# A change to a kernel

A Trainium2 kernel in raw Bass for eight cores. Each change is traced through the code before it is run; then its result is given, and at the end why.

## The inputs

The reference program's inputs, by name, type and shape, before any split over the cores:

~~~text
L0_attn_x: float32 [16, 2048, 1024]
L0_attn_W_r: float32 [1024, 1024]
L0_attn_W_k: float32 [1024, 1024]
L0_attn_W_v: float32 [1024, 1024]
L0_attn_W_w: float32 [1024, 1024]
L0_attn_W_o: float32 [1024, 1024]
L0_attn_u: float32 [16, 64]
L0_attn_tm_r: float32 [1024]
L0_attn_tm_k: float32 [1024]
L0_attn_tm_v: float32 [1024]
L0_attn_tm_w: float32 [1024]
L0_attn_ln_w: float32 [64]
L0_attn_ln_b: float32 [64]
L0_ffn_w_gate: float32 [4096, 1024]
L0_ffn_w_up: float32 [4096, 1024]
L0_ffn_w_down: float32 [1024, 4096]
~~~

## The kernel

This version passes the check below. Parts that the changes do not touch are left out, as marked.

~~~python
import contextlib
import numpy as np
import ml_dtypes
import concourse.bass as bass
import concourse.mybir as mybir
from concourse.bass_utils import run_bass_kernel_spmd
F32 = mybir.dt.float32
F16 = mybir.dt.float16
BF16 = mybir.dt.bfloat16
F8 = mybir.dt.float8e4
AF = mybir.ActivationFunctionType
ALU = mybir.AluOpType
AX = mybir.AxisListType
BQ, T, D, H, DH = 2, 2048, 1024, 16, 64
FF = 4096
NT = 16
SEQ = 8
NG = 32
EPS = 1e-5
RND = 1536.0
# ... lines 21 to 32 left out
def build():
    nc = bass.Bass("TRN2", target_bir_lowering=False, dynamic_dma_scratch_size=2048)
    ext = lambda n, s, d=F32: nc.dram_tensor(n, s, d, kind="ExternalInput").ap()
    scr = lambda n, s, d: nc.dram_tensor(n, s, d, kind="Internal").ap()
    x_h = ext("x", [BQ * T, D])
    wf_h = {k: ext("w%st" % k, [D, D]) for k in "wrkvo"}
    wg_h, wu_h, wd_h = ext("wgt", [D, FF]), ext("wut", [D, FF]), ext("wdt", [FF, D])
    cf_h = ext("cf", [128, 306])
    cb_h = ext("cb", [128, 322], BF16)
    out_h = nc.dram_tensor("out", [BQ * T, D], F32, kind="ExternalOutput").ap()
    g8_h, u8_h, d8_h = scr("g8", [D, FF], F8), scr("u8", [D, FF], F8), scr("d8", [FF, D], F8)
    x1_h = scr("x1", [BQ * T, D], F32)
    es = contextlib.ExitStack()
    with es:
        def alloc(stack, name, shape, d):
            return stack.enter_context(nc.sbuf_tensor(name, shape, d))
        S = lambda name: es.enter_context(nc.semaphore(name))
        cf = alloc(es, "cf_s", [128, 306], F32)
        cb = alloc(es, "cb_s", [128, 322], BF16)
        wsc = alloc(es, "wsc", [128, 16], F32)
# ... lines 53 to 58 left out
        with contextlib.ExitStack() as ea:
# ... lines 60 to 71 left out
            q8 = [A("q8_%d" % i, [128, 1024], F8) for i in range(2)]
# ... lines 73 to 86 left out
            on = A("on", [128, 8, 256], BF16)
            xr = [A("xres%d" % i, [128, 1024], F32) for i in range(2)]
            bS = A("bS", [128, 32], F32)
            hinv = A("hinv", [128, 32], F32)
            ftr = A("ftr", [128, 8, 4], F32)
            bst = A("bst", [128, 2, 12], F32)
            mv = A("mv", [128, 2, 2], F32)
            rsd = A("rsd", [128, 2], F32)
            nb = A("nb", [128, 2], F32)
            vsum = A("vsum", [128, 2, 16], F32)
        with contextlib.ExitStack() as eb:
            B = lambda n, s, d: alloc(eb, n, s, d)
# ... lines 99 to 107 stand in the diff
            mv2 = B("mv2", [128, 2], F32)
            rs2 = B("rs2", [128, 2], F32)
            nb2 = B("nb2", [128, 2], F32)
            hmx = B("hmx", [128, 4], F32)
            dqg = B("dqg", [128, 2], F32)
# ... lines 113 to 124 stand in the diff
        q_c = [S("q_const%d" % i) for i in range(2)]
        q_W = {k: S("q_W" + k) for k in "wrko"}
        q_stg = [S("q_stg%d" % i) for i in range(NSTG)]
        q_xin = [S("q_xin%d" % i) for i in range(2)]
        q_T = [S("q_T%d" % i) for i in range(2)]
        q_ktT = [S("q_ktT%d" % i) for i in range(2)]
        q_xres = [S("q_xres%d" % i) for i in range(2)]
# ... lines 132 to 139 stand in the diff
        v_lnst, v_nb, v_col, v_mix, v_kt, v_ak, v_b, v_st, v_mask, v_t1, v_on, v_x1 = [
            S("v_" + k) for k in ("lnst", "nb", "col", "mix", "kt", "ak", "b", "st", "mask",
                                  "t1", "on", "x1")]
        v_wv, v_abs, v_acc, v_thr, v_q8 = [S("v_" + k) for k in ("wv", "abs", "acc", "thr", "q8")]
        v_vb, v_rw, s_rw = [S(k) for k in ("v_vb", "v_rw", "s_rw")]
        p_w, p_r, p_args, p_k, p_b, p_v, p_o, p_sc, p_kv, p_far, p_av, p_var, p_wsum = [
            S("p_" + k) for k in ("w", "r", "args", "k", "b", "v", "o", "sc", "kv", "far",
# ... lines 147 to 156 stand in the diff
            j, r = i // 32, i % 32
            return rows(wd_h, r) if j == 2 else block((wg_h, wu_h)[j], r)
# ... lines 159 to 164 stand in the diff
            return mixb[(4 * m + MIXI[kind]) % 3]
        def wide(w):
            return w.rearrange("(k p) o -> p k o", p=128)
        def sum_range(n):
            a = sum(SUM_TILES[:max(n, 0)])
            return range(a, a + (SUM_TILES[n] if 0 <= n < Q0 else 0))
        def qnt_count(n):
            return QNT_TILES[n - Q0] if Q0 <= n < Q0 + len(QNT_TILES) else 0
        blk = es.enter_context(nc.Block())
        @blk.sync
        def _(sy):
            for i, (dst, src) in enumerate(((cf, cf_h), (cb, cb_h))):
                sy.dma_start(out=dst[:], in_=src).then_inc(q_c[i], 16)
            def load_x(m):
                for g in range(2):
                    if m >= 1:
                        sy.wait_ge(s_xln, 2 * (m - 1) + g + 1)
                    sy.dma_start(out=xin[g][:], in_=rows(x_h, 2 * m + g)).then_inc(q_xin[g], 16)
            def turn_x(m):
                sy.wait_ge(v_col, m + 1)
                for g in range(2):
                    sy.wait_ge(s_xln, 2 * m + g + 1)
                    sy.dma_start_transpose(out=xT[:, :, 16 + 128 * g:144 + 128 * g],
                                           in_=xln[g][:]).then_inc(q_T[g], 16)
            def turn_kt(m):
                for h in range(2):
                    sy.wait_ge(v_kt, 4 * m + 2 * h + 2)
                    if m >= 1:
                        sy.wait_ge(p_kv, 4 * m)
                    sy.dma_start_transpose(
# ... lines 195 to 197 left out
            def load_xres(n):
                for g in range(2):
                    if n >= 1:
                        sy.wait_ge(q_x1st[g], 16 * n)
                    sy.dma_start(out=xr[g][:], in_=rows(x_h, 2 * n + g)).then_inc(q_xres[g], 16)
            def store_x1(n):
                for g in range(2):
                    sy.wait_ge(v_x1, 4 * n + 2 * g + 2)
                    sy.dma_start(out=rows(x1_h, 2 * n + g), in_=xr[g][:]).then_inc(q_x1st[g], 16)
            def load_gate_up():
                for i in range(2):
                    sy.wait_ge(q_q8[i], 16 * 32)
                sy.wait_ge(p_w, 4 * NT)
                sy.wait_ge(p_r, 4 * NT)
                sy.dma_start(out=wg[:], in_=wide(g8_h)).then_inc(q_w8[0], 16)
                sy.wait_ge(p_k, 4 * NT)
                sy.wait_ge(p_v, 4 * NT)
                sy.dma_start(out=wu[:], in_=wide(u8_h)).then_inc(q_w8[1], 16)
# ... lines 216 to 223 stand in the diff
            def tr_h(g):
                sy.wait_ge(v_hqb, g + 1)
                if g >= 2:
                    sy.wait_ge(p_up, 8 * (g - 1))
# ... lines 228 to 236 stand in the diff
            turn_x(1)
            load_x(2)
            turn_kt(0)
            for n in range(NT):
                if n + 3 < NT:
                    load_x(n + 3)
                load_xres(n)
                if n + 2 < NT:
                    turn_x(n + 2)
                if n + 1 < NT:
                    turn_kt(n + 1)
                if n == NT - 2:
                    load_gate_up()
                if n == NT - 1:
                    load_down()
                    tr_h(0)
                    tr_h(1)
# ... lines 254 to 279 stand in the diff
                gp.dma_start(out=stg[j % NSTG][:], in_=src).then_inc(q_stg[j % NSTG], 16)
            def sum_free(i):
                if i < 0:
                    gp.wait_ge(v_wv, 8 + i + 1)
                elif i % 2:
                    gp.wait_ge(v_abs, i // 2 + 1)
                else:
                    gp.wait_ge(s_abs, i // 2 + 1)
            def refill(i):
                if i + NSTG < NCHUNK:
                    gp.wait_ge(v_q8, i + 1)
                    stage(8 + NCHUNK + i + NSTG, chunk_src(i + NSTG))
            def put(i):
                gp.wait_ge(v_q8, i + 1)
                gp.dma_start(out=chunk_dst(i), in_=q8[i % 2][:]).then_inc(q_q8[i % 2], 16)
            gp.dma_start(out=W["w"][:], in_=wide(wf_h["w"])).then_inc(q_W["w"], 16)
            gp.dma_start(out=W["r"][:], in_=wide(wf_h["r"])).then_inc(q_W["r"], 16)
            for c in range(NSTG):
                stage(c, rows(wf_h["v"], c))
            gp.dma_start(out=W["k"][:], in_=wide(wf_h["k"])).then_inc(q_W["k"], 16)
            for c in range(NSTG, 8):
                gp.wait_ge(v_wv, c - NSTG + 1)
                stage(c, rows(wf_h["v"], c))
            gp.dma_start(out=W["o"][:], in_=wide(wf_h["o"])).then_inc(q_W["o"], 16)
            for n in range(NT):
                for i in sum_range(n):
                    sum_free(i - NSTG)
                    stage(8 + i, chunk_src(i))
                if n == Q0:
                    for i in range(NSTG):
                        sum_free(NCHUNK - NSTG + i)
                        stage(8 + NCHUNK + i, chunk_src(i))
                a = sum(QNT_TILES[:max(n - Q0, 0)])
                for i in range(a, a + qnt_count(n)):
                    if i >= LAG:
                        put(i - LAG)
                        refill(i - LAG)
                if n + 1 == Q0 + len(QNT_TILES):
# ... lines 318 to 323 stand in the diff
            def sum_chunk(n):
                i = sums[0]
                if i in sum_range(n):
                    sc.wait_ge(q_stg[(8 + i) % NSTG], 16 * ((8 + i) // NSTG + 1))
                    sc.activation(stg[(8 + i) % NSTG][:], stg[(8 + i) % NSTG][:], AF.Abs,
                                  accum_out=acc[:, i:i + 1]).then_inc(s_abs, 1)
                    sums[0] += 2
            def q_chunk(n):
                if qn[1] >= qnt_count(n):
                    return
                i = qn[0]
                j = 8 + NCHUNK + i
# ... lines 336 to 338 left out
                sc.activation(stg[j % NSTG][:], stg[j % NSTG][:], AF.Identity, bias=big_c,
                              scale=wsc[:, i // 32:i // 32 + 1]).then_inc(s_rw, 1)
                qn[0] += 1
                qn[1] += 1
            def ln_rstd(m):
                sc.wait_ge(v_lnst, m + 1)
                sc.activation(rsd[:], mv[:, :, 1], AF.Ln, bias=eps_c)
                sc.drain()
                sc.activation(rsd[:], rsd[:], AF.Exp, scale=-0.5).then_inc(s_lnr, 1)
            def ln_apply(m):
                sc.wait_ge(v_nb, m + 1)
                for g in range(2):
                    if m >= 1:
                        sc.wait_ge(q_T[g], 16 * m)
                    sc.activation(xln[g][:], xin[g][:], AF.Identity, bias=nb[:, g:g + 1],
                                  scale=rsd[:, g:g + 1]).then_inc(s_xln, 1)
            def w_evac(m, u):
                g, hf = u // 2, u % 2
# ... lines 357 to 359 left out
                sc.activation(lp[:, g, hf * 512:(hf + 1) * 512], bank(U_BANK[u]), AF.Exp, scale=-1.0
                              ).then_inc(s_w, 1)
                if hf:
                    sc.drain()
                    sc.activation(lp[:, g, :], lp[:, g, :], AF.Ln, bias=c4_c, scale=C4
                                  ).then_inc(s_l, 1)
            def r_evac(m, u):
# ... lines 367 to 369 left out
                sc.activation(rr[m % 2][:, 2 * u:2 * u + 2, :].rearrange("p a b -> p (a b)"),
                              bank(U_BANK[u]), AF.Exp, scale=-1.0).then_inc(s_re, 1)
            def r_fin(m, h):
                r = rr[m % 2][:, 4 * h:4 * h + 4, :].rearrange("p a b -> p (a b)")
                sc.drain()
                sc.activation(r, r, AF.Ln, bias=one_c)
                sc.drain()
                sc.activation(r, r, AF.Exp, scale=-1.0).then_inc(s_rr, 1)
            def decay(m, rc):
# ... lines 379 to 382 left out
                a = bank(2 + rc % 2)[:, 0:260].rearrange("p (c t) -> p c t", t=65)
# ... lines 384 to 388 left out
            def ek(m, p):
                sc.wait_ge(p_k, 4 * m + p + 1)
                for h in range(2):
                    sc.activation(ekb[p % 2][:, h * 256:(h + 1) * 256],
                                  bank(4 + p % 2)[:, h * 256:(h + 1) * 256], AF.Exp,
                                  bias=up[:, 2 * p + h:2 * p + h + 1]).then_inc(s_ek, 1)
            def v_evac(m, u):
                g, hf = u // 2, u % 2
# ... lines 397 to 400 left out
                sc.activation(vv[:, g, hf * 512:(hf + 1) * 512], bank(u % 2), AF.Copy
                              ).then_inc(s_v, 1)
            def square(n, c):
# ... lines 404 to 406 left out
                sc.activation(osq[c % 2][:], bank(6 + c % 2), AF.Square).then_inc(s_sq, 1)
            def rs(n, c):
# ... lines 409 to 412 left out
                sc.activation(rstd[:], bank(5), AF.Ln, bias=eps_c, scale=1.0 / DH)
                sc.drain()
                sc.activation(rstd[:], rstd[:], AF.Exp, scale=-0.5).then_inc(s_rstd, 1)
            def unit(m, i):
                if m < NT:
                    if i < 4:
                        w_evac(m, i)
                    else:
                        r_evac(m, i - 4)
                    if i == 5:
                        r_fin(m, 0)
            def ln2(g):
                sc.wait_ge(v_st2, g + 1)
                sc.activation(rs2[:, 0:1], mv2[:, 1:2], AF.Ln, bias=eps_c)
                sc.drain()
# ... lines 428 to 434 stand in the diff
                    unit(n + 1, 2 * c)
                    if c >= 1:
                        rs(n, c - 1)
                    square(n, c)
                    unit(n + 1, 2 * c + 1)
                    if c < 3:
                        sum_chunk(n)
                    if n == NT - 1:
                        (ln2, h_apply)[c % 2](c // 2)
                    if c >= 1:
                        q_chunk(n)
                rs(n, 3)
            def part_b(n):
                m = n + 1
                if m < NT:
# ... lines 450 to 465 left out
                    if m + 2 < NT:
# ... lines 467 to 476 left out
                unit(0, i)
            ln_rstd(1)
            ln_apply(1)
            part_b(-1)
            for n in range(NT):
                part_a(n)
                part_b(n)
            def silu(g, fc):
                k = 8 * g + fc
                sc.wait_ge(p_gate, k + 1)
                if k >= 2:
# ... lines 488 to 503 stand in the diff
            sums = [1]
            def sum_chunk(n):
                i = sums[0]
                if i in sum_range(n):
                    v.wait_ge(q_stg[(8 + i) % NSTG], 16 * ((8 + i) // NSTG + 1))
                    v.tensor_reduce(acc[:, i:i + 1], stg[(8 + i) % NSTG][:], axis=AX.X, op=ALU.add,
                                    apply_absolute_value=True).then_inc(v_abs, 1)
                    sums[0] += 2
            def q_chunk(n, last=False):
                if not last:
                    sum_chunk(n)
# ... lines 515 to 526 left out
            def q_end(i):
# ... lines 528 to 530 left out
                v.tensor_scalar(q8[i % 2][:], stg[(8 + NCHUNK + i) % NSTG][:], -BIG, None, ALU.add,
                                saturate=False).then_inc(v_q8, 1)
            def center_v():
                for c in range(8):
# ... lines 535 to 537 left out
                    v.drain()
                    v.scalar_tensor_tensor(W["v"][:, c, :].rearrange("p (h j) -> p h j", j=64),
                                           vsum[:, c % 2, :].unsqueeze(2).broadcast_to((128, 16, 64)),
                                           -1.0 / 64, w3, ALU.mult, ALU.add).then_inc(v_wv, 1)
            def w_total():
                v.wait_ge(s_abs, NCHUNK // 2)
                v.drain()
                v.reduce_sum(wsc[:, 12:15], acc[:].rearrange("p (j c) -> p j c", j=3), axis=AX.X
                             ).then_inc(v_acc, 1)
            def w_scales():
                v.wait_ge(p_wsum, 1)
                v.tensor_scalar(wsc[:, 9:12], ps[:, 7 * 512:7 * 512 + 3], 1.0 / (FF * D), 1e-5,
                                ALU.mult, ALU.max)
                v.drain()
                v.reciprocal(wsc[:, 0:3], wsc[:, 9:12])
                v.tensor_scalar(wsc[:, 6:9], wsc[:, 9:12], 1.0 / 127.0, None, ALU.mult)
                v.drain()
                v.engine_nop().then_inc(v_thr, 1)
            def ln_stats(m):
                for g in range(2):
                    v.wait_ge(q_xin[g], 16 * (m + 1))
                    for hf in range(2):
                        v.bn_stats(bst[:, g, 6 * hf:6 * hf + 6], xin[g][:, 512 * hf:512 * (hf + 1)])
                v.drain()
                v.bn_aggr(mv[:, 0, :], bst[:, 0, :])
                v.bn_aggr(mv[:, 1, :], bst[:, 1, :])
                v.drain()
                v.engine_nop().then_inc(v_lnst, 1)
            def ln_nb(m):
# ... lines 567 to 569 left out
                v.scalar_tensor_tensor(nb[:], mv[:, :, 0], -1.0, rsd[:], ALU.mult, ALU.mult
# ... lines 571 to 576 left out
            def delta(m):
# ... lines 578 to 580 left out
                v.drain()
            def mix(kind, m, a, b):
# ... lines 583 to 587 left out
                for dc in range(a, b):
                    v.scalar_tensor_tensor(dst[:, dc, :], dx[:, dc, :],
                                           tm[:, i * 8 + dc:i * 8 + dc + 1],
                                           xT[:, dc, 15:271], ALU.mult, ALU.add
                                           ).then_inc(v_mix, 1)
            def ak_pair(m, p):
# ... lines 594 to 606 left out
                v.tensor_mul(flat(kt).rearrange("p (a b) -> p a b", b=64),
                             bank(4 + p % 2).rearrange("p (a b) -> p a b", b=64),
# ... lines 609 to 613 left out
            def factors():
                h3 = hinv[:].rearrange("p (a b) -> p a b", b=4)
                v.drain()
                v.tensor_mul(ftr[:, :, 1:4], h3[:, :, 0:3], h3[:, :, 1:4])
                v.tensor_copy(ftr[:, :, 0:1], h3[:, :, 0:1])
                v.drain()
            def b_copy(m):
# ... lines 621 to 623 left out
                v.tensor_copy(bS[:], bank(6)[:, 0:32]).then_inc(v_b, 1)
            def times_b(m):
# ... lines 626 to 628 left out
                for g in range(2):
                    v.wait_ge(s_v, 4 * m + 2 * g + 2)
                    v.tensor_tensor(
# ... lines 632 to 634 left out
                        ALU.mult).then_inc(v_vb, 1)
            def by_head(t):
                return t.rearrange("p (a b) -> p a b", a=8)
            def state(n, c):
# ... lines 639 to 648 left out
                elif c < 4:
# ... lines 650 to 652 left out
                    v.tensor_mul(by_head(st[c % 2][:]), by_head(bank(4)),
                                 ftr[:, :, c:c + 1].broadcast_to((128, 8, 64))).then_inc(v_st, 1)
                else:
                    v.wait_ge(p_kv, k)
                    v.tensor_mul(by_head(st32[:]), by_head(bank(4)),
                                 hinv[:].rearrange("p (a b) -> p a b", b=4)[:, :, 3:4]
                                 .broadcast_to((128, 8, 64))).then_inc(v_st, 1)
            def mask(n, g):
# ... lines 661 to 663 left out
                v.tensor_mul(sf[g][:].rearrange("p (h t) -> p h t", t=64),
                             bank(2, 2).rearrange("p (h t) -> p h t", t=64),
                             mstr.unsqueeze(1).broadcast_to((128, 16, 64))).then_inc(v_mask, 1)
            def norm1(n, c):
# ... lines 668 to 670 left out
                v.scalar_tensor_tensor(tt[:], bank(6 + c % 2), lnw, rstd[:], ALU.mult, ALU.mult
                                       ).then_inc(v_t1, 1)
            def norm2(n, c):
                if c == 0 and n >= 1:
                    v.wait_ge(p_o, 4 * n)
                v.wait_ge(v_t1, 4 * n + c + 1)
                v.scalar_tensor_tensor(on[:, :, c * 64:(c + 1) * 64], by_head(tt[:]), lnb,
                                       rr[n % 2][:, :, c * 64:(c + 1) * 64], ALU.add, ALU.mult
                                       ).then_inc(v_on, 1)
            def o_add(n, u):
                g, hf = u // 2, u % 2
                v.wait_ge(p_o, 4 * n + u + 1)
                if hf == 0:
                    v.wait_ge(q_xres[g], 16 * (n + 1))
# ... lines 685 to 693 stand in the diff
                v.wait_ge(s_ln2, g + 1)
                v.scalar_tensor_tensor(nb2[:, 0:1], mv2[:, 0:1], -1.0, rs2[:, 1:2], ALU.mult,
                                       ALU.mult).then_inc(v_nb2, 1)
            def h_quant(g):
                i = g % 2
                v.wait_ge(s_h, g + 1)
                v.reduce_max(hmx[:, 0:1], hh[:], axis=AX.X, apply_absolute_value=True)
                v.drain()
                v.tensor_scalar_max(hmx[:, 1:2], hmx[:, 0:1], 1e-5)
                v.drain()
                v.reciprocal(hmx[:, 2:3], hmx[:, 1:2])
                v.tensor_mul(dqg[:, i:i + 1], hmx[:, 1:2], wsc[:, 6:7])
                v.tensor_mul(dqu[:, i:i + 1], hmx[:, 1:2], wsc[:, 7:8])
# ... lines 707 to 717 stand in the diff
                    w_total()
                for c in range(4):
                    state(n, c + 1)
                    kind, a = "kkvv"[c], 4 * (c % 2)
                    if m < NT:
                        mix(kind, m, a, a + 4)
                    if n == Q0 and c == 0:
                        w_scales()
                    if c >= 1:
                        q_chunk(n)
                        norm1(n, c - 1)
                        norm2(n, c - 1)
                    if n == NT - 1:
                        if c == 2:
                            h_quant(0)
                        if c == 0:
                            v.wait_ge(v_q8, NCHUNK)
                        if c % 2 == 0:
                            stats2(c // 2)
                        else:
                            nbias2(c // 2)
                if m + 1 < NT:
                    v.drain()
                    column(m + 1)
            def part_b(n):
                m = n + 1
                if m < NT:
# ... lines 745 to 748 left out
                if n == NT - 1:
                    h_quant(1)
                if m < NT:
# ... lines 752 to 762 left out
                    if m + 2 < NT:
                        ln_stats(m + 2)
                    q_chunk(n)
                    if m + 1 < NT:
# ... lines 767 to 769 left out
                    if m + 2 < NT:
                        ln_nb(m + 2)
                if n >= 0:
                    if m < NT:
                        mask(m, 1)
                    for u in range(4):
                        o_add(n, u)
                        if m + 1 < NT:
# ... lines 778 to 780 left out
                elif m + 1 < NT:
# ... lines 782 to 798 left out
            v.drain()
# ... lines 800 to 803 left out
            for n in range(NT):
                part_a(n)
                part_b(n)
            def prod(g, fc):
                k = 8 * g + fc
                v.wait_ge(p_up, k + 1)
                v.wait_ge(s_sil, k + 1)
                dst = gu[g % 2][:, fc * 512:(fc + 1) * 512]
                v.scalar_tensor_tensor(dst, bank(2 + fc % 2), dqu[:, g % 2:g % 2 + 1],
                                       sil[fc % 2][:], ALU.mult, ALU.mult).then_inc(v_gu, 1)
                v.drain()
                v.reduce_max(gmx[:, fc:fc + 1], dst, axis=AX.X, apply_absolute_value=True)
            def g_quant(g):
                v.drain()
                v.reduce_max(gsc[:, 0:1], gmx[:], axis=AX.X)
                v.drain()
# ... lines 820 to 857 stand in the diff
                t.wait_ge(q_c[i], 16)
            def w_unit(m, u):
                g, hf = u // 2, u % 2
                if u == 0:
                    t.wait_ge(v_mix, 32 * m + 8)
                    if m == 0:
                        t.wait_ge(q_W["w"], 16)
                if u < 2 and m >= 1:
                    t.wait_ge(v_mask, 2 * m)
                if u >= 2 and m >= 2:
                    t.wait_ge(v_x1, 4 * (m - 2) + u - 1)
                elif u >= 2 and m == 1:
                    t.wait_ge(s_v, u + 1)
                a = mixbuf("w", m)
                for kc in range(8):
                    i = t.matmul(bank(U_BANK[u]), a[:, kc, g * 128:(g + 1) * 128],
                                 W["w"][:, kc, hf * 512:(hf + 1) * 512],
                                 start=(kc == 0), stop=(kc == 7))
                i.then_inc(p_w, 1)
            def r_unit(m, u):
# ... lines 878 to 883 left out
                for h in range(2):
                    rc = 2 * u + h
                    for kc in range(8):
                        i = t.matmul(bank(U_BANK[u])[:, h * 256:(h + 1) * 256],
                                     W["r"][:, kc, rc * 128:(rc + 1) * 128], a[:, kc, :],
                                     start=(kc == 0), stop=(kc == 7))
                i.then_inc(p_r, 1)
            def unit(m, i):
                if m < NT:
# ... lines 893 to 896 left out
            def args(m, rc):
# ... lines 898 to 903 left out
                for g in range(2):
                    i = t.matmul(bank(2 + rc % 2)[:, g * 130:(g + 1) * 130],
                                 lp[:, g, rc * 128:(rc + 1) * 128], cmat, start=True, stop=True)
                i.then_inc(p_args, 1)
            def k_pair(m, p):
# ... lines 909 to 914 left out
                elif p == 1:
# ... lines 916 to 921 left out
                for h in range(2):
                    rc = 2 * p + h
                    for kc in range(8):
                        i = t.matmul(bank(4 + p % 2)[:, h * 256:(h + 1) * 256],
                                     W["k"][:, kc, rc * 128:(rc + 1) * 128], a[:, kc, :],
                                     start=(kc == 0), stop=(kc == 7))
                i.then_inc(p_k, 1)
            def b_pair(m, p):
# ... lines 930 to 932 left out
                for h in range(2):
                    for g in range(2):
                        c = 16 * g + 2 * (2 * p + h)
                        i = t.matmul(bank(6)[:, c:c + 2], re[p % 2][:, h, g * 128:(g + 1) * 128],
                                     hsel, start=True, stop=True)
                i.then_inc(p_b, 1)
            def v_unit(m, u):
                g, hf = u // 2, u % 2
# ... lines 941 to 949 left out
                for kc in range(8):
                    i = t.matmul(bank(u % 2), a[:, kc, g * 128:(g + 1) * 128],
                                 W["v"][:, kc, hf * 512:(hf + 1) * 512],
                                 start=(kc == 0), stop=(kc == 7))
                i.then_inc(p_v, 1)
            def o_unit(n, u):
                g, hf = u // 2, u % 2
                if n == 0 and u == 0:
                    t.wait_ge(q_W["o"], 16)
                if hf == 0:
                    t.wait_ge(v_on, 4 * n + 2 * g + 2)
                if u < 2 and n + 1 < NT:
                    t.wait_ge(s_v, 4 * (n + 1) + u + 3)
                elif u < 2:
                    t.wait_ge(v_x1, 4 * (n - 1) + u + 1)
                if u == 2:
                    t.wait_ge(s_rstd, 4 * n + 4)
                    if n + 1 < NT:
                        t.wait_ge(v_ak, 4 * (n + 1) + 4)
                for kc in range(8):
                    i = t.matmul(bank(O_BANK[u]), on[:, kc, g * 128:(g + 1) * 128],
                                 W["o"][:, kc, hf * 512:(hf + 1) * 512],
                                 start=(kc == 0), stop=(kc == 7))
# ... lines 973 to 975 left out
            def front(n, g):
# ... lines 977 to 981 left out
                for rc in range(8):
                    for hp in (0, 64):
                        for rb in (0, 64):
                            tok = slice(128 * g + rb, 128 * g + rb + 64)
# ... lines 986 to 989 left out
            def kv(n, c):
# ... lines 991 to 996 left out
                t.matmul(bank(4), ident, st[c % 2][:], start=True, stop=False)
# ... lines 998 to 1004 left out
            def av(n, c):
                g, rb = c // 2, 64 * (c % 2)
                tok = slice(c * 64, (c + 1) * 64)
# ... lines 1008 to 1011 left out
                elif c >= 2:
                    t.wait_ge(v_t1, 4 * n + c - 1)
                elif n >= 1:
                    t.wait_ge(v_x1, 4 * n)
# ... lines 1016 to 1023 left out
                def within(hp, rc):
                    h = slice((2 * rc + hp // 64) * 64, (2 * rc + hp // 64 + 1) * 64)
# ... lines 1026 to 1041 left out
            def var(n, c):
                t.wait_ge(s_sq, 4 * n + c + 1)
                if c == 0 and n >= 1:
                    t.wait_ge(v_x1, 4 * (n - 1) + 3)
                if c >= 1:
                    t.wait_ge(s_rstd, 4 * n + c)
                t.matmul(bank(5), bones, osq[c % 2][:], start=True, stop=True).then_inc(p_var, 1)
            def w_sums():
                t.wait_ge(v_acc, 1)
                t.wait_ge(v_x1, 4 * Q0)
                t.matmul(ps[:, 7 * 512:7 * 512 + 3], ones, wsc[:, 12:15], start=True, stop=True
# ... lines 1053 to 1064 left out
            def part_b(n):
                m = n + 1
                if m < NT:
# ... lines 1068 to 1084 left out
                if n >= 0:
                    for u in range(4):
                        o_unit(n, u)
                        if u == 1 and m < NT:
# ... lines 1089 to 1094 left out
            for n in range(NT):
                part_a(n)
                part_b(n)
            def gate_up(g, fc):
                k = 8 * g + fc
                if fc == 0:
                    t.wait_ge(q_hT, 16 * (g + 1))
                if k >= 2:
                    t.wait_ge(v_gu, k - 1)
                for b, w, done in ((fc % 2, wg, p_gate), (2 + fc % 2, wu, p_up)):
                    for kc in range(8):
                        i = t.matmul(bank(b), hqT[g % 2][:, kc, :],
# ... lines 1107 to 1133 stand in the diff
    x = f("L0_attn_x")
    cf = np.zeros((128, 306), np.float32)
    cf[:, 0:128] = 1.0
    s = np.arange(128)[:, None]
    for j in range(2):
        t = np.arange(65)[None, :]
        cf[:, 128 + 65 * j:193 + 65 * j] = (s // 64 == j) * np.where(s % 64 >= t, 0.5, -0.5)
    for m, k in enumerate(["tm_w", "tm_r", "tm_k", "tm_v"]):
        cf[:, 258 + 8 * m:266 + 8 * m] = f("L0_attn_" + k).reshape(8, 128).T
    cf[:, 290:298] = f("L0_attn_u").reshape(8, 128).T
    cf[:, 298] = np.tile(f("L0_attn_ln_w"), 2)
    cf[:, 299] = np.tile(f("L0_attn_ln_b"), 2)
# ... lines 1146 to 1166 left out
~~~

## The check

Each version is built for the chip and then run in the instruction-level simulator with its race detector on. The run must end, and the outputs must be finite and agree with the reference within bounds. A version can fail by a data race, a semaphore race, a deadlock, NaN or inf, wrong values, a read of memory that it has not written, or a refusal by the build. The simulator fills memory that was never written with NaN and refuses most reads of bytes that still belong to an earlier tile.

## Change 1, to the kernel above

~~~diff
--- before.py
+++ after.py
@@ -99,9 +99,9 @@
             wg = B("wg_s", [128, 8, FF], F8)
             wu = B("wu_s", [128, 8, FF], F8)
             wd = B("wd_s", [128, 32, D], F8)
-            x1 = [B("x1_%d" % i, [128, 1024], F32) for i in range(4)]
+            xh = [B("xh%d" % i, [128, 1024], F32) for i in range(2)]
+            xf = [B("xf%d" % i, [128, 1024], F32) for i in range(2)]
             hh = B("hh", [128, 1024], F32)
-            hq = B("hq", [128, 1024], F16)
             hqb = B("hqb", [128, 1024], BF16)
             hqT = [B("hqT%d" % i, [128, 8, 128], BF16) for i in range(2)]
             bst2 = B("bst2", [128, 12], F32)
@@ -113,12 +113,14 @@
             dqu = B("dqu", [128, 2], F32)
             gmx = B("gmx", [128, 8], F32)
             gsc = B("gsc", [128, 8], F32)
-            dqd = B("dqd", [128, 2], F32)
+            dqd = B("dqd", [128, 4], F32)
+            ndq = B("ndq", [128, 4], F32)
+            sil = [B("sil%d" % i, [128, 512], F32) for i in range(2)]
             gu = [B("gu%d" % i, [128, FF], F32) for i in range(2)]
-            gq = B("gq", [128, FF], F16)
             gqb = B("gqb", [128, FF], BF16)
-            gqT = B("gqT", [128, 32, 128], BF16)
-            sil = [B("sil%d" % i, [128, 512], F32) for i in range(2)]
+            gqT = B("gqT", [128, 2, 32, 128], BF16)
+            gs = B("gs", [128, 3, 16, 128], BF16)
+            ws = B("ws", [128, 3, 16, 512], F8)
         ps = es.enter_context(nc.psum_tensor("ps", [128, 4096], F32))
         def bank(b, k=1):
             return ps[:, b * 512:(b + k) * 512]
@@ -132,8 +134,9 @@
         q_x1st = [S("q_x1st%d" % i) for i in range(2)]
         q_q8 = [S("q_q8%d" % i) for i in range(2)]
         q_w8 = [S("q_w8%s" % i) for i in "gud"]
-        q_x1 = [S("q_x1_%d" % i) for i in range(4)]
-        q_out = [S("q_out%d" % i) for i in range(4)]
+        q_xh = [S("q_xh%d" % i) for i in range(2)]
+        q_xf = [S("q_xf%d" % i) for i in range(2)]
+        q_out = [S("q_out%d" % i) for i in range(2)]
         s_lnr, s_xln, s_w, s_l, s_re, s_rr, s_E, s_ek, s_v, s_sq, s_rstd, s_abs = [
             S("s_" + k) for k in ("lnr", "xln", "w", "l", "re", "rr", "E", "ek", "v", "sq",
                                   "rstd", "abs")]
@@ -147,10 +150,11 @@
                                   "av", "var", "wsum")]
         p_of = {"w": p_w, "r": p_r, "k": p_k, "v": p_v}
         (s_ln2, s_h, s_sil) = [S("s_" + k) for k in ("ln2", "h", "sil")]
-        v_st2, v_nb2, v_gu, v_out = [S("v_" + k) for k in ("st2", "nb2", "gu", "out")]
+        v_st2, v_nb2, v_gu = [S("v_" + k) for k in ("st2", "nb2", "gu")]
         p_gate, p_up, p_dn = [S("p_" + k) for k in ("gate", "up", "dn")]
+        v_gs, v_ws, v_dn, g_ws = S("v_gs"), S("v_ws"), S("v_dn"), S("g_ws")
         v_gqb, v_hqb = S("v_gqb"), S("v_hqb")
-        q_gT, q_hT = S("q_gT"), S("q_hT")
+        q_gT, q_hT = [S("q_gT%d" % i) for i in range(2)], S("q_hT")
         def block(h, i):
             return h[(i // 4) * 128:(i // 4 + 1) * 128, (i % 4) * 1024:(i % 4 + 1) * 1024]
         def chunk_src(i):
@@ -159,6 +163,18 @@
         def chunk_dst(i):
             j, r = i // 32, i % 32
             return rows(d8_h, r) if j == 2 else block((g8_h, u8_h)[j], r)
+        MORDER = [3, 5, 4, 1, 7, 2, 6]
+        INTO = {1: ((0, 0, 1), (1, 1, 1)), 2: ((1, 0, 1), (1, 1, -1)), 3: ((0, 1, 1), (1, 1, 1)),
+                4: ((0, 0, 1), (1, 0, 1)), 5: ((0, 1, 1), (0, 0, -1)), 6: ((1, 1, 1),),
+                7: ((0, 0, 1),)}
+        def a_of(i, kc):
+            return {1: gs[:, 0, kc, :], 2: gs[:, 1, kc, :], 3: gqT[:, 0, kc, :],
+                    4: gqT[:, 1, 16 + kc, :], 5: gs[:, 2, kc, :], 6: gqT[:, 1, kc, :],
+                    7: gqT[:, 0, 16 + kc, :]}[i]
+        def b_of(i, kc):
+            return {1: ws[:, 0, kc, :], 2: wd[:, kc, 0:512], 3: wd[:, kc, 512:1024],
+                    4: wd[:, 16 + kc, 0:512], 5: wd[:, 16 + kc, 512:1024], 6: ws[:, 1, kc, :],
+                    7: ws[:, 2, kc, :]}[i]
         def rows(h, g):
             return h[g * 128:(g + 1) * 128, :]
         def mixbuf(kind, m):
@@ -216,8 +232,8 @@
             def load_down():
                 sy.wait_ge(v_ak, 4 * NT)
                 sy.wait_ge(p_args, 8 * NT)
-                for g in range(3):
-                    sy.dma_start(out=x1[g][:], in_=rows(x1_h, g)).then_inc(q_x1[g], 16)
+                for g in range(2):
+                    sy.dma_start(out=xh[g][:], in_=rows(x1_h, g)).then_inc(q_xh[g], 16)
                 for i in range(2):
                     sy.wait_ge(q_q8[i], 16 * (NCHUNK // 2))
                 sy.dma_start(out=wd[:], in_=wide(d8_h)).then_inc(q_w8[2], 16)
@@ -228,9 +244,21 @@
                 sy.dma_start_transpose(out=hqT[g % 2][:], in_=hqb[:]).then_inc(q_hT, 16)
             def tr_g(g):
                 sy.wait_ge(v_gqb, g + 1)
-                if g >= 1:
-                    sy.wait_ge(p_dn, g)
-                sy.dma_start_transpose(out=gqT[:], in_=gqb[:]).then_inc(q_gT, 16)
+                if g >= 2:
+                    sy.wait_ge(p_dn, 7 * (g // 2))
+                sy.dma_start_transpose(out=gqT[:, g % 2, :, :], in_=gqb[:]).then_inc(q_gT[g % 2], 16)
+            def load_xh(g):
+                sy.wait_ge(s_h, g - 1)
+                sy.dma_start(out=xh[g % 2][:], in_=rows(x1_h, g)).then_inc(q_xh[g % 2], 16)
+            def load_xf(p):
+                for i in range(2):
+                    if p >= 1:
+                        sy.wait_ge(q_out[i], 16 * p)
+                    sy.dma_start(out=xf[i][:], in_=rows(x1_h, 2 * p + i)).then_inc(q_xf[i], 16)
+            def store_out(p):
+                for i in range(2):
+                    sy.wait_ge(v_dn, 7 * p + 5 + 2 * i)
+                    sy.dma_start(out=rows(out_h, 2 * p + i), in_=xf[i][:]).then_inc(q_out[i], 16)
             load_x(0)
             turn_x(0)
             load_x(1)
@@ -254,26 +282,23 @@
                 store_x1(n)
             for i in range(2):
                 sy.wait_ge(q_x1st[i], 16 * NT)
-            tr_g(0)
-            for g in range(NG):
-                if g >= 1:
-                    sy.wait_ge(v_out, g)
-                    sy.dma_start(out=rows(out_h, g - 1), in_=x1[(g - 1) % 4][:]
-                                 ).then_inc(q_out[(g - 1) % 4], 16)
-                    if g + 2 < NG:
-                        if g >= 2:
-                            sy.wait_ge(q_out[(g - 2) % 4], 16 * ((g - 2) // 4 + 1))
-                        sy.dma_start(out=x1[(g + 2) % 4][:], in_=rows(x1_h, g + 2)
-                                     ).then_inc(q_x1[(g + 2) % 4], 16)
-                if g + 2 < NG:
-                    tr_h(g + 2)
+            load_xh(2)
+            load_xf(0)
+            load_xh(3)
+            for g in range(1, NG):
+                tr_g(g - 1)
+                if g % 2 and g >= 3:
+                    store_out((g - 3) // 2)
                 if g + 1 < NG:
-                    tr_g(g + 1)
-            sy.wait_ge(v_out, NG)
-            sy.dma_start(out=rows(out_h, NG - 1), in_=x1[(NG - 1) % 4][:]
-                         ).then_inc(q_out[(NG - 1) % 4], 16)
-            for i in range(4):
-                sy.wait_ge(q_out[i], 16 * (NG // 4))
+                    tr_h(g + 1)
+                if g + 3 < NG:
+                    load_xh(g + 3)
+                if g % 2 and g >= 3:
+                    load_xf((g - 1) // 2)
+            tr_g(NG - 1)
+            store_out(NG // 2 - 1)
+            for i in range(2):
+                sy.wait_ge(q_out[i], 16 * (NG // 2))
         @blk.gpsimd
         def _(gp):
             def stage(j, src):
@@ -318,6 +343,19 @@
                     for i in range(NCHUNK - LAG, NCHUNK):
                         put(i)
                         refill(i)
+            gp.wait_ge(q_w8[2], 16)
+            gp.wait_ge(v_x1, 4 * NT)
+            for i in range(2):
+                gp.wait_ge(q_x1st[i], 16 * NT)
+            for q in range(4):
+                k = slice(4 * q, 4 * q + 4)
+                gp.tensor_tensor(ws[:, 1, k, :], wd[:, k, 0:512], wd[:, k, 512:1024], ALU.add,
+                                 saturate=False).then_inc(g_ws, 1)
+            for q in range(4):
+                k = slice(4 * q, 4 * q + 4)
+                gp.tensor_tensor(ws[:, 0, k, :], wd[:, k, 0:512],
+                                 wd[:, 16 + 4 * q:20 + 4 * q, 512:1024], ALU.add,
+                                 saturate=False).then_inc(g_ws, 1)
         @blk.scalar
         def _(sc):
             sums, qn = [0], [0, 0]
@@ -428,7 +466,7 @@
                 sc.activation(rs2[:, 1:2], rs2[:, 0:1], AF.Exp, scale=-0.5).then_inc(s_ln2, 1)
             def h_apply(g):
                 sc.wait_ge(v_nb2, g + 1)
-                sc.activation(hh[:], x1[g % 4][:], AF.Identity, bias=nb2[:, 0:1],
+                sc.activation(hh[:], xh[g % 2][:], AF.Identity, bias=nb2[:, 0:1],
                               scale=rs2[:, 1:2]).then_inc(s_h, 1)
             def part_a(n):
                 for c in range(4):
@@ -488,16 +526,13 @@
                     sc.wait_ge(v_gu, k - 1)
                 sc.activation(sil[fc % 2][:], bank(fc % 2), AF.Silu,
                               scale=dqg[:, g % 2:g % 2 + 1]).then_inc(s_sil, 1)
-            for fc in range(8):
-                silu(0, fc)
             for g in range(NG):
                 for fc in range(8):
-                    if g + 1 < NG:
-                        silu(g + 1, fc)
-                    if fc == 2 and g + 2 < NG:
-                        ln2(g + 2)
-                    if fc == 4 and g + 2 < NG:
-                        h_apply(g + 2)
+                    silu(g, fc)
+                    if g >= 1 and fc == 2 and g + 1 < NG:
+                        ln2(g + 1)
+                    if g >= 1 and fc == 4 and g + 1 < NG:
+                        h_apply(g + 1)
         @blk.vector
         def _(v):
             qn = [0, 0]
@@ -685,9 +720,9 @@
                 cols = slice(hf * 512, (hf + 1) * 512)
                 v.tensor_add(xr[g][:, cols], xr[g][:, cols], bank(O_BANK[u])).then_inc(v_x1, 1)
             def stats2(g):
-                v.wait_ge(q_x1[g % 4], 16 * (g // 4 + 1))
-                v.bn_stats(bst2[:, 0:6], x1[g % 4][:, 0:512])
-                v.bn_stats(bst2[:, 6:12], x1[g % 4][:, 512:1024])
+                v.wait_ge(q_xh[g % 2], 16 * (g // 2 + 1))
+                v.bn_stats(bst2[:, 0:6], xh[g % 2][:, 0:512])
+                v.bn_stats(bst2[:, 6:12], xh[g % 2][:, 512:1024])
                 v.drain()
                 v.bn_aggr(mv2[:], bst2[:]).then_inc(v_st2, 1)
             def nbias2(g):
@@ -707,11 +742,11 @@
                 v.drain()
                 v.tensor_scalar(hmx[:, 3:4], hmx[:, 2:3], 127.0, None, ALU.mult)
                 v.drain()
-                v.tensor_scalar(hq[:], hh[:], hmx[:, 3:4], RND, ALU.mult, ALU.add)
                 if g >= 1:
                     v.wait_ge(q_hT, 16 * g)
-                v.drain()
-                v.tensor_scalar(hqb[:], hq[:], -RND, None, ALU.add).then_inc(v_hqb, 1)
+                v.tensor_scalar(hqb[:].bitcast(F16), hh[:], hmx[:, 3:4], RND, ALU.mult, ALU.add)
+                v.drain()
+                v.tensor_scalar(hqb[:], hqb[:].bitcast(F16), -RND, None, ALU.add).then_inc(v_hqb, 1)
             def part_a(n):
                 m = n + 1
                 if n == Q0:
@@ -820,38 +855,94 @@
                 v.tensor_scalar_max(gsc[:, 1:2], gsc[:, 0:1], 1e-5)
                 v.drain()
                 v.reciprocal(gsc[:, 2:3], gsc[:, 1:2])
-                v.tensor_mul(dqd[:, g % 2:g % 2 + 1], gsc[:, 1:2], wsc[:, 8:9])
+                v.tensor_mul(dqd[:, g % 4:g % 4 + 1], gsc[:, 1:2], wsc[:, 8:9])
                 v.drain()
                 v.tensor_scalar(gsc[:, 3:4], gsc[:, 2:3], 127.0, None, ALU.mult)
+                v.tensor_scalar(ndq[:, g % 4:g % 4 + 1], dqd[:, g % 4:g % 4 + 1], -1.0, None, ALU.mult)
+                if g >= 1:
+                    v.wait_ge(q_gT[(g - 1) % 2], 16 * ((g - 1) // 2 + 1))
                 v.drain()
                 for hf in range(2):
-                    v.tensor_scalar(gq[:, hf * 2048:(hf + 1) * 2048],
+                    v.tensor_scalar(gqb[:, hf * 2048:(hf + 1) * 2048].bitcast(F16),
                                     gu[g % 2][:, hf * 2048:(hf + 1) * 2048],
                                     gsc[:, 3:4], RND, ALU.mult, ALU.add)
-                if g >= 1:
-                    v.wait_ge(q_gT, 16 * g)
-                v.drain()
-                v.tensor_scalar(gqb[:], gq[:], -RND, None, ALU.add).then_inc(v_gqb, 1)
-            def final(g):
-                v.wait_ge(p_dn, g + 1)
-                v.scalar_tensor_tensor(x1[g % 4][:], bank(4, 2), dqd[:, g % 2:g % 2 + 1],
-                                       x1[g % 4][:], ALU.mult, ALU.add).then_inc(v_out, 1)
-            for fc in range(8):
-                prod(0, fc)
-            g_quant(0)
+                v.drain()
+                v.tensor_scalar(gqb[:], gqb[:].bitcast(F16), -RND, None, ALU.add).then_inc(v_gqb, 1)
+            def w_sum(i):
+                if i == 0:
+                    v.wait_ge(q_w8[2], 16)
+                    for r in range(2):
+                        v.wait_ge(q_x1st[r], 16 * NT)
+                q = i % 4
+                k, l = slice(4 * q, 4 * q + 4), slice(16 + 4 * q, 20 + 4 * q)
+                if i < 4:
+                    v.tensor_tensor(ws[:, 2, k, :], wd[:, l, 0:512], wd[:, l, 512:1024], ALU.add,
+                                    saturate=False).then_inc(v_ws, 1)
+                elif i < 8:
+                    v.wait_ge(v_ws, q + 1)
+                    v.tensor_tensor(wd[:, l, 0:512], wd[:, l, 0:512], wd[:, k, 0:512], ALU.subtract,
+                                    saturate=False).then_inc(v_ws, 1)
+                else:
+                    v.wait_ge(g_ws, q + 1)
+                    v.tensor_tensor(wd[:, k, 512:1024], wd[:, k, 512:1024], wd[:, l, 512:1024],
+                                    ALU.subtract, saturate=False).then_inc(v_ws, 1)
+            def g_sum(p, i):
+                a11, a12 = gqT[:, 0, 0:16, :], gqT[:, 0, 16:32, :]
+                a21, a22 = gqT[:, 1, 0:16, :], gqT[:, 1, 16:32, :]
+                if i == 0:
+                    v.wait_ge(q_gT[0], 16 * (p + 1))
+                    if p >= 1:
+                        v.wait_ge(p_dn, 7 * p)
+                    v.tensor_tensor(gs[:, 2, :, :], a11, a12, ALU.add).then_inc(v_gs, 1)
+                elif i == 1:
+                    v.wait_ge(q_gT[1], 16 * (p + 1))
+                    v.tensor_tensor(gs[:, 0, :, :], a11, a22, ALU.add).then_inc(v_gs, 1)
+                elif i == 2:
+                    v.wait_ge(v_gs, 5 * p + 1)
+                    v.tensor_tensor(a12, a12, a22, ALU.subtract).then_inc(v_gs, 1)
+                elif i == 3:
+                    v.tensor_tensor(gs[:, 1, :, :], a21, a22, ALU.add).then_inc(v_gs, 1)
+                else:
+                    v.wait_ge(v_gs, 5 * p + 4)
+                    v.tensor_tensor(a21, a21, a11, ALU.subtract).then_inc(v_gs, 1)
+            def final(p):
+                for j, i in enumerate(MORDER):
+                    v.wait_ge(p_dn, 7 * p + j + 1)
+                    if j == 0:
+                        for r in range(2):
+                            v.wait_ge(q_xf[r], 16 * (p + 1))
+                    v.drain()
+                    for r, hf, sign in INTO[i]:
+                        col = (2 * p + r) % 4
+                        acc_x = xf[r][:, hf * 512:(hf + 1) * 512]
+                        z = v.scalar_tensor_tensor(acc_x, bank(4 + (7 * p + j) % 4),
+                                                   (dqd if sign > 0 else ndq)[:, col:col + 1],
+                                                   acc_x, ALU.mult, ALU.add)
+                    z.then_inc(v_dn, 1)
             for g in range(NG):
                 for fc in range(8):
-                    if g + 1 < NG:
-                        prod(g + 1, fc)
-                    if fc == 1 and g + 2 < NG:
-                        stats2(g + 2)
-                    if fc == 3 and g + 2 < NG:
-                        nbias2(g + 2)
-                    if fc == 5 and g + 2 < NG:
-                        h_quant(g + 2)
-                if g + 1 < NG:
-                    g_quant(g + 1)
-                final(g)
+                    prod(g, fc)
+                    if 1 <= g < NG - 1:
+                        if fc == 1:
+                            stats2(g + 1)
+                        if fc == 3:
+                            nbias2(g + 1)
+                        if fc == 5:
+                            h_quant(g + 1)
+                    if g == 0 and fc >= 4:
+                        w_sum(fc - 4)
+                    if g == 1 and fc % 2 == 0:
+                        w_sum(4 + fc // 2)
+                    if g == 2 and fc < 4:
+                        w_sum(8 + fc)
+                    if g >= 2 and g % 2 == 0 and fc >= 3:
+                        g_sum(g // 2 - 1, fc - 3)
+                g_quant(g)
+                if g >= 2 and g % 2 == 0:
+                    final(g // 2 - 1)
+            for i in range(5):
+                g_sum(NG // 2 - 1, i)
+            final(NG // 2 - 1)
         @blk.tensor
         def _(t):
             for i in range(2):
@@ -1107,27 +1198,33 @@
                                      w[:, kc, fc * 512:(fc + 1) * 512],
                                      start=(kc == 0), stop=(kc == 7))
                     i.then_inc(done, 1)
-            def down(g):
-                t.wait_ge(q_gT, 16 * (g + 1))
-                if g >= 1:
-                    t.wait_ge(v_out, g)
-                for hf in range(2):
-                    for kc in range(32):
-                        i = t.matmul(bank(4 + hf), gqT[:, kc, :],
-                                     wd[:, kc, hf * 512:(hf + 1) * 512],
-                                     start=(kc == 0), stop=(kc == 31))
-                i.then_inc(p_dn, 1)
+            def down(p):
+                if p == 0:
+                    t.wait_ge(v_ws, 12)
+                    t.wait_ge(g_ws, 8)
+                for j, i in enumerate(MORDER):
+                    q = 7 * p + j
+                    if i == 3:
+                        t.wait_ge(q_gT[0], 16 * (p + 1))
+                    elif i == 4:
+                        t.wait_ge(q_gT[1], 16 * (p + 1))
+                    else:
+                        t.wait_ge(v_gs, 5 * p + {5: 1, 1: 2, 7: 3, 2: 4, 6: 5}[i])
+                    if q >= 4:
+                        t.wait_ge(v_dn, q - 3)
+                    for kc in range(16):
+                        z = t.matmul(bank(4 + q % 4), a_of(i, kc), b_of(i, kc),
+                                     start=(kc == 0), stop=(kc == 15))
+                    z.then_inc(p_dn, 1)
             t.wait_ge(v_x1, 4 * NT)
             t.wait_ge(q_w8[0], 16)
             t.wait_ge(q_w8[1], 16)
-            for fc in range(8):
-                gate_up(0, fc)
-            t.wait_ge(q_w8[2], 16)
             for g in range(NG):
                 for fc in range(8):
-                    if g + 1 < NG:
-                        gate_up(g + 1, fc)
-                down(g)
+                    gate_up(g, fc)
+                if g >= 2 and g % 2 == 0:
+                    down(g // 2 - 1)
+            down(NG // 2 - 1)
     return nc
 def _prep_inputs(ip):
     f = lambda k: np.asarray(ip[k], np.float32)
~~~

### Trace

1. Hunks in order.
 - Buffers: `x1` x4 becomes `xh` x2 and `xf` x2; `hq` and `gq` go; `sil` moves ahead of `gu`; `gqT` doubles; `gs`, `ws` and `ndq` are new; `dqd` widens to 4.
 - Semaphores: `q_xh`, `q_xf`, `q_out` (2), `q_gT` (2), `v_gs`, `v_ws`, `v_dn`, `g_ws`; `v_out` and `q_x1` go.
 - Tables `MORDER`, `INTO`, `a_of`, `b_of`: seven products per tile pair.
 - sync: new loads, stores and transposes, loop over `g` from 1.
 - gpsimd: eight fp8 adds into `ws`.
 - scalar: silu no longer runs one tile ahead; `h_apply` reads `xh`.
 - vector: in-place F16/BF16 rounding, `w_sum`, `g_sum`, `final` by pair.
 - tensor: `down(p)` on banks 4 to 7.

2. Algebra. A11, A12 are the halves of `gqT[:,0]`; A21, A22 those of `gqT[:,1]`. `b_of`: M1 takes `ws0` = B11+B22, M2 B11, M3 the rewritten B12-B22, M4 the rewritten B21-B11, M5 B22, M6 `ws1` = B11+B12, M7 `ws2` = B21+B22. `a_of`: A11+A22, A21+A22, A11, A22, A11+A12, A21-A11, A12-A22. Required: C11=M1+M4-M5+M7, C12=M3+M5, C21=M2+M4, C22=M1-M2+M3+M6. `INTO` gives each term and sign. The row scale is applied per output row after the integer product, so differing scales for the two tiles do no harm.

3. Exactness. Quantized activations lie within 127, so sums lie within 254, which bf16 holds exactly. Ternary weights give sums within 2, exact in fp8. The products accumulate in fp32 PSUM. The values survive.

4. Is `wd` overwritten while an old value is needed? `wd[l,0:512]` is rewritten after `v.wait_ge(v_ws, q + 1)`, when `ws2` quarter q is made; gpsimd never reads that block. `wd[k,512:1024]` is rewritten after `g_ws >= q+1`, when `ws1` quarter q is made; gpsimd's second loop reads only `wd[k,0:512]` and `wd[l,512:1024]`, never rewritten. The tensor engine starts behind `v_ws` 12 and `g_ws` 8. Totals: 4+4+4 and 4+4. These agree.

5. `g_sum(p,i)`. i=0 needs `q_gT[0] >= 16(p+1)` and, for later pairs, `p_dn >= 7p`, so `gs` is free. i=2 rewrites A12 after `v_gs >= 5p+1`, when A11+A12 has been read. i=4 rewrites A21 after 5p+4, when A21+A22 has been read. The tensor engine never reads old A12 or A21. Its wait table `{5: 1, 1: 2, 7: 3, 2: 4, 6: 5}` matches i=0..4 in order.

6. PSUM. Product q goes to bank 4+q%4. q=4 waits `v_dn >= 1`, which is product 0's evacuation; q=104 waits 101, product 100's. Gate/up stays on banks 0 to 3. First use follows `t.wait_ge(v_x1, 4 * NT)`, so phase A's outputs are evacuated. No bank is shared in time.

7. `final`. Each product begins with `v.drain()`, so the previous update of the same `xf` quarter has landed; two updates within a product touch different quarters. Row 0 takes M3, M5, M4, M1, M7: complete at `v_dn` 7p+5. Row 1 ends at 7p+7. `store_out` waits exactly these. `dqd` columns 2p%4 and the next are intact, since `g_quant(2p+2)` writes another column.

8. Does sync deadlock? Start: `load_xh(2)` needs `s_h` 1, `load_xf(0)` nothing, `load_xh(3)` `s_h` 2; both applies are in `part_a(15)`. g=1: `tr_g(0)` needs `v_gqb` 1; `tr_h(2)` needs `v_hqb` 3, from vector tile 1; `load_xh(4)` needs `s_h` 3. g=2: `tr_g(1)` needs `v_gqb` 2, given at the end of vector tile 1, so `g_sum(0,1)` in tile 2 is served. g=3: `tr_g(2)` needs `p_dn` 7 and `v_gqb` 3; `down(0)` follows gate_up(2), `final(0)` follows `g_quant(2)`. `store_out(0)` needs `v_dn` 7, then `tr_h(4)` needs `v_hqb` 5 from tile 3, whose hqT(3) was moved at g=2. `load_xf(1)` follows `q_out`. No cycle.

9. Middle and last trips. g=16: `tr_g(15)` needs `p_dn` 49, from `down(6)` in tile 14. g=31: `tr_g(30)` needs `p_dn` 105 from `down(14)` in tile 30; `store_out(14)`; `load_xf(15)`. Vector's `g_quant(31)` needs `q_gT[0]` 256, given by `tr_g(30)`. After the loop come `tr_g(31)`, five `g_sum(15,i)`, `down(15)`, `final(15)`, `store_out(15)`; `q_out` ends at 256.

10. Scalar against vector. In tile g, vector runs prod 1, `stats2(g+1)`, prod 2, prod 3, `nbias2`; scalar runs silu 2, `ln2`, silu 3, silu 4, `h_apply`. `ln2` needs only prod 1 before it; `h_quant` at fc 5 follows `h_apply`. `hh` is rewritten after `v_nb2`, which vector gives after the previous `h_quant`. The alternating `dqg` column was last read by tile g-1's silus, already consumed by prod.

11. In-place rounding. `hqb` viewed as F16 is written after `q_hT >= 16*g`, then a drain, then read and written at the same addresses, both two bytes wide. The Trainium skill's SBUF two-port warning on the Vector page concerns partial overlap; here overlap is exact. `gqb` waits tile g-1's transpose likewise.

12. Space, in bytes per partition. wg, wu, wd 98304; xh, xf 16384; hh 4096; hqb 2048; hqT 4096; smalls 200; sil 4096; gu 32768; gqb 8192; gqT 16384; gs 12288; ws 24576: 223432. cf, cb, wsc add 1932: 225364. The Trainium skill gives 224 KiB active, 229376; the declared scratch of 2048 leaves 227328. Margin 1964, less alignment and anything in the unseen lines 53 to 58; the named constants fit as slices of `cf` and `cb`. It fits on printed lines.

13. Overlay on phase A. `ws` writes wait `v_x1` 4*NT and both `q_x1st`; vector's `w_sum(0)` waits `q_x1st` before `gqb`, `gs` or `gu[1]` are written; `tr_g` and the later loads follow sync's own `q_x1st` waits. One shift is early: `bst2` and its neighbours move from about 126976 to 124928 and are written in `part_a(15)` behind `v.wait_ge(v_q8, NCHUNK)`. The phase A owner there is in left-out lines; nothing printed shows a clash.

14. Operand rules. gpsimd adds SBUF only; vector takes one PSUM input in `final`; all inputs start at partition 0; bf16 against fp8 was the former matmul pairing. The two transposes stay on the sync queue.

15. Weighing. No fault followed from the printed lines. The riskiest access is the in-place rewrite of `wd[k,512:1024]`, closed by `v.wait_ge(g_ws, q + 1)`. Residual doubt lies in the thin space margin and the shifted small buffers. The forecast is a pass.

Verdict before the run: it passes the check (chance of passing: 77 in 100).

### Result

The version passed the check. It also gave the right result on a Trainium2 chip.

## Why change 1 passed

A near version failed with a data race:

~~~text
RaceCondition: Single-core race (core 0)
WRITE(sil0) without proper synchronization with prior op READ(xres1) that updates q_x1st1 to 256, but this WRITE only waited on q_x1st1 >= 240. The prior op is SDMA packets on HWDGE queue of SP (qSPDynamicHW) engines 0,1,2,3,4,5,6,7,8,9,10,11,12,13,14,15 (#168 on engine 0).
Prior Instruction I-428 :  SP DMACopy out=[dt.float32@x1_set+4063232:[[1024, 128], [1, 1024]]] in=[dt.float32@xres1_set:[[1024, 128], [1, 1024]]] queue=qSPDynamicHW mode=Copy oob_is_err=True cce_op=AluOpType.bypass single_packet=False ant_dge_precooked=True  update:S[q_x1st1]+=16
[cut]
~~~

From that version to this one:

~~~diff
--- before.py
+++ after.py
@@ -116,4 +116,5 @@
             dqd = B("dqd", [128, 4], F32)
             ndq = B("ndq", [128, 4], F32)
+            sil = [B("sil%d" % i, [128, 512], F32) for i in range(2)]
             gu = [B("gu%d" % i, [128, FF], F32) for i in range(2)]
             gqb = B("gqb", [128, FF], BF16)
@@ -121,5 +122,4 @@
             gs = B("gs", [128, 3, 16, 128], BF16)
             ws = B("ws", [128, 3, 16, 512], F8)
-            sil = [B("sil%d" % i, [128, 512], F32) for i in range(2)]
         ps = es.enter_context(nc.psum_tensor("ps", [128, 4096], F32))
         def bank(b, k=1):
@@ -872,4 +872,6 @@
                 if i == 0:
                     v.wait_ge(q_w8[2], 16)
+                    for r in range(2):
+                        v.wait_ge(q_x1st[r], 16 * NT)
                 q = i % 4
                 k, l = slice(4 * q, 4 * q + 4), slice(16 + 4 * q, 20 + 4 * q)
~~~

Phase B reuses phase A's SBUF, so each early phase B write must follow phase A's last use of those bytes. The latest is `store_x1(15)` reading `xr`, which counts `q_x1st` to 256.

In the near version `sil` stood last, after `ws`, and the message names WRITE(sil0) against READ(xres1): ordered only to 240. From the code, that 240 likely comes through `load_xres(15)`, which waits `16 * n`. The compute engines behind `v_x1` inherit that and not the final store. Scalar's first `silu` has no `q_x1st` wait.

This version puts `sil` before `gu`, about 94 KB lower by a sum of the printed shapes. The bytes `sil0` had now belong to `ws`, in plane `ws[:, 2]`. Vector fills that plane only after `v.wait_ge(q_x1st[r], 16 * NT)`, the other differing lines. Gpsimd waits the same count before filling planes 0 and 1. `gu[0]`, written before the vector wait, ends tens of KB below the range where `xres0` can lie.

The rule is the message's: a compute engine's write needs proper synchronization with the DMA's prior read, here the one that updates `q_x1st1` to 256. That each version without one of the two edits fails alone is not run. `wd` rewrites and pair counts also hold by their printed waits.

The trace in hindsight. The forecast was right. Step 13 decided it, through `q_x1st`, but it never placed `sil` or `gu[0]` against `xres`, and step 15 ranked the `wd` rewrite as riskiest.

Step 13, "`ws` writes wait `v_x1` 4*NT": only gpsimd's eight do. Vector's four wait `q_w8[2]` and `q_x1st`, and `v_x1` is vector's own count.

Step 13, "One shift is early": `hqb` and `hqT` also move, each 2048 bytes lower. `hqb` is first written in the last `part_a`, and `hqT` by sync's `tr_h(0)` and `tr_h(1)`, which wait for `v_hqb`.

The result settles the space margin and the shifted small buffers, both of which rested on left-out lines.

To carry over. When SBUF is reused between phases and buffers are reordered, find which new buffer lies over the last DMA-read buffer. Then check that its first writer on each engine waits for that DMA's final count, since a wait inherited through a load can be one store short.
